# A change to a kernel

A Trainium2 kernel in raw Bass. Each change is traced through the code before it is run; then its result is given, and at the end why.

## The inputs

The reference program's inputs, by name, type and shape:

~~~text
L0_attn_hidden: float32 [4, 1024, 128]
L0_attn_Wk: float32 [32, 128]
L0_attn_Wv: float32 [32, 128]
L0_attn_Wq: float32 [32, 128]
L0_attn_Wo: float32 [128, 32]
L0_attn_ckw: float32 [32, 4]
L0_attn_ckb: float32 [32]
L0_attn_cvw: float32 [32, 4]
L0_attn_cvb: float32 [32]
L0_attn_cqw: float32 [32, 4]
L0_attn_cqb: float32 [32]
L0_attn_mW1: float32 [32, 32]
L0_attn_mW2: float32 [32, 32]
L0_attn_aW: float32 [32, 128]
L0_attn_ab: float32 [32]
L0_attn_eW: float32 [32, 128]
L0_attn_eb: float32 [32]
L0_attn_tW: float32 [32, 128]
L0_attn_tb: float32 [32]
L0_attn_norm_g: float32 [128]
L0_attn_gW: float32 [128, 128]
L0_attn_gb: float32 [128]
L0_ffn_Wqkv: float32 [6, 128, 3072]
L0_ffn_q_scale: float32 [6, 64]
L0_ffn_k_scale: float32 [6, 64]
L0_ffn_Wo: float32 [6, 1024, 128]
L0_ffn_ln_g: float32 [6, 128]
L0_ffn_ln_b: float32 [6, 128]
L0_ffn_W1: float32 [6, 128, 682]
L0_ffn_b1: float32 [6, 682]
L0_ffn_W2: float32 [6, 341, 128]
L0_ffn_b2: float32 [6, 128]
~~~

## The kernel

This version passes the check below. Parts that the changes do not touch are left out, as marked.

~~~python
from contextlib import ExitStack
import numpy as np
import concourse.bass as bass
from concourse import mybir
ALU = mybir.AluOpType
ACT = mybir.ActivationFunctionType
AX = mybir.AxisListType
F32 = mybir.dt.float32
BF16 = mybir.dt.bfloat16
P = 128
LN_EXP = "natural_log_exp_and_others"
SIGMOID = "sigmoid_and_others"
# ... lines 13 to 17 left out
    DH = q_scale.shape[1]
# ... lines 19 to 21 left out
    B = 4
    WIN = P // B
    NW = x_mid.shape[1] // DIM
    S = NW * WIN
# ... lines 26 to 32 left out
        def sb(name, shape, dt=F32):
            return ctx.enter_context(nc.sbuf_tensor(name, shape, dt))
# ... lines 35 to 47 left out
        ident = sb("ident", [P, P])
# ... lines 49 to 70 left out
    (XS, MS, w1, b1c, b2c, qks, ident, ones, spreadb, maskb, R0, R2, b6) = (e[k] for k in (
        "XS", "MS", "w1", "b1c", "b2c", "qks", "ident", "ones", "spreadb", "maskb", "R0", "R2", "b6"))
    DIM, DH, HALF, NW, HC, LAYERS, PAIRS, WIN, B = (e[k] for k in ("DIM", "DH", "HALF", "NW", "HC", "LAYERS", "PAIRS", "WIN", "B"))
# ... lines 74 to 77 left out
        def sb(name, shape, dt=F32):
            return ctx.enter_context(nc.sbuf_tensor(name, shape, dt))
        def sem(name):
            return nc.alloc_semaphore(name)
        X = sb("X0", [P, NW * DIM])
# ... lines 83 to 88 left out
        t_mm = sem("t_mm"); t_lo = sem("t_lo"); t_up = sem("t_up")
        loads(nc, e, dict(X=X, lng=lng, lnb=lnb, b1r=b1r, maskf=maskf, x_in=x_in, s_in=s_in, w1_in=w1_in, m_in=m_in))
        layer_norm(nc, dict(DIM=DIM, NW=NW, x_ready=None), X, None, "mid")
        block = ctx.enter_context(nc.Block())
        banks = [R0[:, 0:512], R0[:, 512:1024], R2[:, 0:512], R2[:, 512:1024]]
# ... lines 94 to 150 left out
    tab, wqkv, wo, w1, w2, b2c, qks, ident, center = (e[k] for k in (
        "tab", "wqkv", "wo", "w1", "w2", "b2c", "qks", "ident", "center"))
    DIM, DH, HALF, LAYERS = (e[k] for k in ("DIM", "DH", "HALF", "LAYERS"))
    X, lng, lnb, b1r, maskf, x_in, s_in, w1_in, m_in = (d[k] for k in (
        "X", "lng", "lnb", "b1r", "maskf", "x_in", "s_in", "w1_in", "m_in"))
# ... lines 156 to 188 left out
        def sb(name, shape, dt=F32):
            return ctx.enter_context(nc.sbuf_tensor(name, shape, dt))
# ... lines 191 to 238 left out
            def link(ins):
                steps[0] += 1
                ins.then_inc(v, 1)
                dve.wait_ge(v, steps[0])
# ... lines 243 to 279 left out
    XS, ident, R0, R2 = (e[k] for k in ("XS", "ident", "R0", "R2"))
# ... lines 281 to 284 left out
        X = ctx.enter_context(nc.sbuf_tensor("X", [P, NW * DIM], F32))
        x_tile = ctx.enter_context(nc.sbuf_tensor("x_tile", [P, 2, P], F32))
        gathered = nc.alloc_semaphore("f_gathered")
        t_mm = nc.alloc_semaphore("f_mm")
        t_ev = nc.alloc_semaphore("f_ev")
        banks = [R0[:, 0:512], R0[:, 512:1024], R2[:, 0:512], R2[:, 512:1024]]
# ... lines 291 to 313 left out
def stream(nc, e):
    (XS, MS, tab, wqkv, wo, w1, w1_now, w2, b1c, b2c, qks, ident, center, ones, spreadb, mask_now, maskb, R0, R2, R4, b6, b7) = (e[k] for k in (
        "XS", "MS", "tab", "wqkv", "wo", "w1", "w1_now", "w2", "b1c", "b2c", "qks", "ident", "center", "ones", "spreadb", "mask_now", "maskb",
        "R0", "R2", "R4", "b6", "b7"))
    DIM, DH, HALF, NW, HC, LAYERS, PAIRS, WIN, HEADS, INNER, TILES, B = (e[k] for k in (
        "DIM", "DH", "HALF", "NW", "HC", "LAYERS", "PAIRS", "WIN", "HEADS", "INNER", "TILES", "B"))
# ... lines 320 to 324 left out
    with ExitStack() as ctx:
        def sb(name, shape, dt=F32):
            return ctx.enter_context(nc.sbuf_tensor(name, shape, dt))
# ... lines 328 to 377 left out
        banks = lambda t: t.rearrange("p (r c k) -> p r c k", r=2, c=PAIRS)
# ... lines 379 to 392 left out
        def here(t, loop):
            return loop or 0 <= t < TILES
        def wait(eng, name, t, loop):
            if loop or t >= 0:
                eng.wait_ge(s[name], t + 1)
# ... lines 398 to 600 left out
        def _(dve):
# ... lines 602 to 623 left out
            def body(n, par, l=None):
# ... lines 625 to 654 left out
                if here(n - 4, l):
# ... lines 656 to 658 left out
                    for c in range(HC):
                        ins = dve.scalar_tensor_tensor(out=activated[:, c, :], in0=b7[:, c * P:(c + 1) * P],
# ... lines 661 to 757 left out
def memory(nc, hidden, proj, cols, mW1T, mW2T, mW2, WoT, gWT, norm_g, gb, mean_in, ident_in, x_mid):
    B, WIN = 4, P // 4
    DIM = gWT.shape[0]
    D = mW1T.shape[0]
    NW = hidden.shape[1] // DIM
    S = NW * WIN
    C = 64
    NC = S // C
    with ExitStack() as ctx:
        def sb(name, shape, dt=F32):
            return ctx.enter_context(nc.sbuf_tensor(name, shape, dt))
        Y = sb("Y", [P, NW * DIM])
        hT = sb("hT", [P, NW, P])
        big = sb("big", [P, 9, S])
# ... lines 772 to 777 stand in the diff
        banks = [first[:, :]] + [p[:, h:h + 512] for p in pairs for h in (0, 512)] + [final[:, :]]
        e = dict(locals())
        e.update(x_ready=None, out=x_mid)
        load_and_norm(nc, e)
        gates(nc, e)
        read = chunks(nc, ctx, e)
        e["RT"] = read
        output(nc, e)
        layer_norm(nc, dict(DIM=DIM, NW=NW, out=x_mid), Y, hidden, "memory")
def load_and_norm(nc, e):
    with ExitStack() as ctx:
        x_in = nc.alloc_semaphore("y_in")
        block = ctx.enter_context(nc.Block())
        @block.sync
        def _(sp):
            sp.dma_start(e["Y"][:, :], e["hidden"]).then_inc(x_in, 16)
# ... lines 794 to 803 stand in the diff
            return ctx.enter_context(nc.sbuf_tensor(name, shape, dt))
        def sem(name):
            return nc.alloc_semaphore(name)
        pw = sb("pw", [P, 6, D])
        cl = sb("cl", [P, 18])
        mean = sb("mean", [P, P])
        sel = sb("sel", [P, B, C])
        PAD = 3
        cin = sb("cin", [P, 3, PAD + S])
        cacc = sb("cacc", [P, 2, S])
        sg = sb("sg", [P, 3, S])
        gm = sb("gm", [P, 3, S])
        inj = sb("inj", [P, 2, S])
        aM = sb("aM", [P, B // 2, S])
        eM = sb("eM", [P, B // 2, S])
        ab = sb("ab", [P, 512])
# ... lines 820 to 826 stand in the diff
        cw = lambda i, j: cl[:, 5 * i + j:5 * i + j + 1]
        @block.sync
        def _(sp):
            sp.dma_start(pw[:, :, :], e["proj"]).then_inc(s["w_in"], 16)
            sp.dma_start(cl[:, :], e["cols"]).then_inc(s["w_in"], 16)
            sp.dma_start(mean[:, :], e["mean_in"]).then_inc(s["w_in"], 16)
        @block.gpsimd
        def _(pool):
# ... lines 835 to 838 left out
            pool.memset(cin[:, :, 0:PAD], 0.0).then_inc(s["pad"], 1)
            pool.memset(inj[:, :, :], 0.0).then_inc(s["pad"], 1)
            for h in range(2):
                t = slice(h * C, (h + 1) * C)
                if h:
                    pool.wait_ge(s["pad"], B + 3)
                pool.tensor_copy(MT[t, :, :].rearrange("p g (c t) -> p (g c) t", t=C),
                                 ident[t, t].unsqueeze(1).to_broadcast([C, B // 2 * NC, C])).then_inc(s["pad"], 1)
# ... lines 847 to 852 stand in the diff
                if g >= 2:
                    pe.wait_ge(s["t_ev"], g - 1)
                for j in range(4):
                    w = 4 * g + j
                    mm = pe.transpose(banks[g % 2][:, j * P:(j + 1) * P], Y[:, w * DIM:(w + 1) * DIM], ident[:, :])
                mm.then_inc(s["t_mm"], 1)
            pe.wait_ge(s["w_in"], 48)
            pe.wait_ge(s["t_ev"], NW // 4)
# ... lines 861 to 880 left out
            for i in range(2):
                for g in range(B // 2):
                    for h in range(H2):
                        pe.wait_ge(s["m_ev"], n - 2)
                        for half in range(2):
                            mm = pe.matmul(banks[5 + n % 3][half * C:(half + 1) * C, :], sel[:, 2 * half + g, :],
# ... lines 887 to 892 stand in the diff
            act.wait_ge(s["w_in"], 48)
            n = 0
            for i in ORDER:
                if i == 5:
                    act.preload_act_table_set(LN_EXP)
                for h in range(H2):
                    src = banks[2 + n % 3][:, :]
# ... lines 900 to 920 left out
            for i in range(3):
                for h in range(H2):
                    act.wait_ge(s["m_mm"], n + 1)
                    act.activation(gm[:, i, 512 * h:512 * h + 512], banks[5 + n % 3][:, :], ACT.Identity,
                                   bias=offset[:, i:i + 1], scale=factor[i]).then_inc(s["m_ev"], 1)
                    n += 1
            for i, dst in ((0, aM), (1, eM)):
                for g in range(B // 2):
                    for h in range(H2):
                        act.wait_ge(s["m_mm"], n + 1)
# ... lines 931 to 936 stand in the diff
            def link(ins):
                steps[0] += 1
                ins.then_inc(s["v"], 1)
                dve.wait_ge(s["v"], steps[0])
            for g in range(NW // 4):
                dve.wait_ge(s["t_mm"], g + 1)
                dve.tensor_copy(hT[:, 4 * g:4 * (g + 1), :].rearrange("p w n -> p (w n)"), banks[g % 2][:, :]).then_inc(s["t_ev"], 1)
            for h in range(H2):
                hs = slice(512 * h, 512 * h + 512)
                dve.wait_ge(s["ex"], 2 * h + 2)
                dve.scalar_tensor_tensor(out=sg[:, 2, hs], in0=sg[:, 2, hs], scalar=0.0, in1=ex[:, :],
                                         op0=ALU.max, op1=ALU.add).then_inc(s["sp"], 1)
            dve.wait_ge(s["p_ev"], 6 * H2)
            dve.wait_ge(s["pad"], B + 1)
# ... lines 951 to 960 stand in the diff
            for i in range(2):
                link(dve.tensor_copy(starts(inj[:, i, :]), starts(gm[:, i, :])))
                link(dve.memset(starts(gm[:, i, :]), 0.0))
            link(dve.memset(starts(aM[:, :, :].rearrange("p b t -> p (b t)")), 0.0))
            link(dve.memset(starts(eM[:, :, :].rearrange("p b t -> p (b t)")), 0.0))
# ... lines 966 to 975 stand in the diff
def release(nc, semaphores):
# ... lines 977 to 1006 stand in the diff
        error_q = sb("error_q", [P, 2, GD])
# ... lines 1008 to 1020 stand in the diff
        block = ctx.enter_context(nc.Block())
        by_g = lambda t: t.rearrange("p (g d) -> p g d", g=G2)
        rows = lambda b: slice(b * D, (b + 1) * D)
        half = lambda b: slice((b // 2) * C, (b // 2 + 1) * C)
        of = lambda b: slice((b % 2) * D, (b % 2 + 1) * D)
        FEATURE, QUERY = banks[0], banks[7]
# ... lines 1027 to 1032 stand in the diff
            body(0, 0)
            body(1, 1)
            with eng.Fori(2, TAIL - 1, 2) as c:
                body(c, 0, True)
                body(c + 1, 1, True)
            for c in range(TAIL, NC + 1):
                body(c, c % 2)
        def wait(eng, name, c, loop=True):
            if loop or c >= 0:
                eng.wait_ge(s[name], c + 1)
        def settled(eng):
            eng.wait_ge(s["momentum_cleared"], 1)
        def here(c, loop):
            return loop or 0 <= c < NC
        def cols(c):
            return bass.ds(c * C, C)
        def last(c):
            return bass.ds(c * C + (C - 1), 1)
        @block.gpsimd
        def _(pool):
            TT = pool.tensor_tensor
# ... lines 1054 to 1087 stand in the diff
                    TT(by_g(error_q[:, par, :]), by_g(error[:, :]), each, ALU.mult).then_inc(s["error_for_queries"], 1)
            drive(pool, body)
        @block.tensor
        def _(pe):
            pe.wait_ge(s["momentum_cleared"], 1)
# ... lines 1093 to 1135 stand in the diff
                        mm = pe.matmul(FEATURE[rows(b), C:2 * C], state[rows(b), par, W2T, 0, :], hidden_t[rows(b), par, :],
                                       start=True, stop=True)
                    mm.then_inc(s["prediction_t_made"], 1)
                    settled(pe)
                    wait(pe, "hidden_ready", c)
                    for b in range(B):
                        mm = pe.matmul(at(TOK, b, D, D), hidden_t[rows(b), par, :], state[rows(b), par, W2T, 0, :],
# ... lines 1143 to 1199 stand in the diff
            for m, src in ((0, e["mW1T"]), (1, e["mW2T"]), (2, e["mW2"])):
                for b in range(B):
# ... lines 1202 to 1318 stand in the diff
def output(nc, e):
    Y, hT, banks, RT = e["Y"], e["hT"], e["banks"], e["RT"]
    B, WIN, DIM, D, NW, S = (e[k] for k in ("B", "WIN", "DIM", "D", "NW", "S"))
    G = 4
    GROUPS = NW // G
    N = G * DIM
    with ExitStack() as ctx:
        def sb(name, shape, dt=F32):
            return ctx.enter_context(nc.sbuf_tensor(name, shape, dt))
        def sem(name):
            return nc.alloc_semaphore(name)
# ... lines 1330 to 1409 left out
def shape_constants(tokens, window, head_dim, batches):
    half = np.arange(0, head_dim, 2, dtype=np.float32)
# ... lines 1412 to 1414 left out
    base = ((half + 0.4 * head_dim) / (1.4 * head_dim)).astype(np.float32)
    power = ((t - tokens // 2) / (window // 2)).astype(np.float32)
    scale = (base[None, :] ** power[:, None]).astype(np.float32)
    inv = np.float32(1.0) / scale
# ... lines 1419 to 1432 left out
    layers, dim, width = W1.shape
# ... lines 1434 to 1449 left out
    hidden = attn("hidden")
# ... lines 1451 to 1454 left out
        hidden=hidden.reshape(batches, windows, window, dim).transpose(0, 2, 1, 3).reshape(P, windows * dim),
        proj=np.stack([attn(n).T for n in ("Wk", "Wv", "Wq", "aW", "eW", "tW")], 1),
        cols=np.tile(np.concatenate([np.concatenate([attn(w), attn(b)[:, None]], 1)
                                     for w, b in (("ckw", "ckb"), ("cvw", "cvb"), ("cqw", "cqb"))]
                                    + [attn(n)[:, None] for n in ("ab", "eb", "tb")], 1), (batches, 1)),
# ... lines 1460 to 1476 left out
~~~

## The check

Each version is built for the chip and then run in the instruction-level simulator with its race detector on. The run must end, and the outputs must be finite and agree with the reference within bounds. A version can fail by a data race, a semaphore race, a deadlock, NaN or inf, wrong values, a read of memory that it has not written, or a refusal by the build. The simulator fills memory that was never written with NaN and refuses most reads of bytes that still belong to an earlier tile.

## Change 1, to the kernel above

~~~diff
--- before.py
+++ after.py
@@ -772,6 +772,10 @@
         ident = sb("m_ident", [P, P])
         MT = sb("MT", [P, B // 2, S])
         E = sb("E", [P, B // 2, S])
+        values_by_token = sb("values_by_token", [P, S])
+        rate = sb("rate", [P, NC, B // 2])
+        keys_norm = sb("keys_norm", [P, NC, B // 2])
+        last_mix = sb("last_mix", [P, NC, B // 2, 2])
         first = ctx.enter_context(nc.psum_tensor("bank0", [P, 512], F32))
         pairs = [ctx.enter_context(nc.psum_tensor(f"pair{i}", [P, 1024], F32)) for i in range(3)]
         final = ctx.enter_context(nc.psum_tensor("bank7", [P, 512], F32))
@@ -794,10 +798,13 @@
             sp.dma_start(e["ident"][:, :], e["ident_in"]).then_inc(x_in, 16)
             sp.wait_ge(x_in, 32)
     layer_norm(nc, dict(DIM=e["DIM"], NW=e["NW"], x_ready=None), e["Y"], None, "start")
-V_, TH, K_, Q_, AQ, BQ, A_, B_, EB = range(9)
+V_, K_, Q_, AQ, BQ, KT, A_, B_, EB = range(9)
 def gates(nc, e):
-    Y, hT, big, ident, MT, E, banks = (e[k] for k in ("Y", "hT", "big", "ident", "MT", "E", "banks"))
+    Y, hT, big, ident, MT, E, banks, pairs = (e[k] for k in ("Y", "hT", "big", "ident", "MT", "E", "banks", "pairs"))
+    values_by_token, rate, keys_norm, last_mix = (e[k] for k in ("values_by_token", "rate", "keys_norm", "last_mix"))
     B, WIN, DIM, D, NW, S, C, NC = (e[k] for k in ("B", "WIN", "DIM", "D", "NW", "S", "C", "NC"))
+    G2 = B // 2
+    GD = G2 * D
     H2 = S // 512
     with ExitStack() as ctx:
         def sb(name, shape, dt=F32):
@@ -820,7 +827,7 @@
         ex = sb("ex", [P, 512])
         offset = sb("offset", [P, 3])
         s = {n: sem("g_" + n) for n in (
-            "w_in pad t_mm t_ev p_mm p_ev m_mm m_ev v abs ex sp conv".split())}
+            "w_in pad t_mm t_ev p_mm p_ev m_mm m_ev v abs ex sp conv mixed k_by_token v_by_token rates_by_token keys_squared rate_ready".split())}
         block = ctx.enter_context(nc.Block())
         ORDER = (3, 4, 5, 0, 1, 2)
         factor, added = (-0.1, 0.9, -0.1), (1.0, 0.05, 0.0)
@@ -847,6 +854,11 @@
             pool.wait_ge(s["pad"], B + 4)
             for i in range(3):
                 pool.memset(offset[:, i:i + 1], added[i]).then_inc(s["pad"], 1)
+            pool.wait_ge(s["rate_ready"], 1)
+            ends = lambda t: t[:, :, :].rearrange("p g (c t) -> p c g t", t=C)[:, :, :, C - 1]
+            for k, mix in ((1, E), (0, MT)):
+                pool.wait_ge(s["mixed"], 2 - k)
+                pool.tensor_tensor(last_mix[:, :, :, k], rate[:, :, :], ends(mix), ALU.mult)
         @block.tensor
         def _(pe):
             for g in range(NW // 4):
@@ -887,6 +899,20 @@
                                            sg[:, i, 512 * h:512 * h + 512], start=True, stop=True)
                         mm.then_inc(s["m_mm"], 1)
                         n += 1
+            def by_token(dst, src, columns, width):
+                for c in range(NC):
+                    for h in range(2):
+                        t = slice(h * C, (h + 1) * C)
+                        mm = pe.matmul(dst[t, c * width:(c + 1) * width], src[t, c * C:(c + 1) * C], ident[t, t][:, columns],
+                                       start=True, stop=True)
+                return mm
+            pe.wait_ge(s["p_ev"], 6 * H2)
+            pe.wait_ge(s["conv"], 1)
+            by_token(pairs[0], big[:, K_, :], slice(0, GD), GD).then_inc(s["k_by_token"], 1)
+            pe.wait_ge(s["conv"], 2)
+            by_token(pairs[1], big[:, V_, :], slice(0, GD), GD).then_inc(s["v_by_token"], 1)
+            pe.wait_ge(s["m_ev"], 3 * H2)
+            by_token(banks[0], gm[:, 2, :], slice(0, GD, D), G2).then_inc(s["rates_by_token"], 1)
         @block.scalar
         def _(act):
             act.preload_act_table_set(SIGMOID)
@@ -931,6 +957,13 @@
                         act.activation(dst[:, g, 512 * h:512 * h + 512], banks[5 + n % 3][:, :], ACT.Identity,
                                        bias=offset[:, i:i + 1], scale=factor[i]).then_inc(s["m_ev"], 1)
                         n += 1
+            act.wait_ge(s["k_by_token"], 1)
+            act.activation(sg[:, 0, :], pairs[0][:, :], ACT.Square).then_inc(s["keys_squared"], 1)
+            act.activation(big[:, KT, :], pairs[0][:, :], ACT.Copy)
+            act.wait_ge(s["rates_by_token"], 1)
+            act.activation(rate[:, :, :].rearrange("p c g -> p (c g)"), banks[0][:, 0:NC * G2], ACT.Copy).then_inc(s["rate_ready"], 1)
+            act.wait_ge(s["v_by_token"], 1)
+            act.activation(values_by_token[:, :], pairs[1][:, :], ACT.Copy)
         @block.vector
         def _(dve):
             steps = [0]
@@ -951,10 +984,12 @@
             link(dve.tensor_scalar(cl[:, 5:10], cl[:, 5:10], 0.2, None, ALU.mult))
             for i, item in ((0, K_), (1, V_), (2, Q_)):
                 link(dve.tensor_scalar(cacc[:, 0, :], cin[:, i, 0:S], cw(i, 0), cw(i, 4), ALU.mult, ALU.add))
-                for j in (1, 2, 3):
-                    dst = big[:, item, :] if j == 3 else cacc[:, j % 2, :]
-                    link(dve.scalar_tensor_tensor(out=dst, in0=cin[:, i, j:j + S], scalar=cw(i, j),
+                for j in (1, 2):
+                    link(dve.scalar_tensor_tensor(out=cacc[:, j % 2, :], in0=cin[:, i, j:j + S], scalar=cw(i, j),
                                                   in1=cacc[:, (j + 1) % 2, :], op0=ALU.mult, op1=ALU.add))
+                dve.scalar_tensor_tensor(out=big[:, item, :], in0=cin[:, i, 3:3 + S], scalar=cw(i, 3),
+                                         in1=cacc[:, 0, :], op0=ALU.mult, op1=ALU.add).then_inc(s["conv"], 1)
+                dve.wait_ge(s["conv"], i + 1)
             dve.wait_ge(s["m_ev"], H2 * (3 + B))
             dve.wait_ge(s["pad"], B + 4)
             starts = lambda t: t.rearrange("p (c t) -> p c t", t=C)[:, :, 0:1]
@@ -966,10 +1001,12 @@
             link(dve.tensor_tensor_scan(big[:, A_, :], gm[:, 0, :], inj[:, 0, :], 0.0, ALU.mult, ALU.add))
             link(dve.tensor_tensor_scan(big[:, EB, :], gm[:, 1, :], inj[:, 1, :], 0.0, ALU.mult, ALU.add))
             link(dve.tensor_tensor_scan(big[:, B_, :], gm[:, 0, :], big[:, EB, :], 0.0, ALU.mult, ALU.add))
-            link(dve.tensor_copy(big[:, TH, :], gm[:, 2, :]))
             fl = lambda t: t.rearrange("p b t -> p (b t)")
-            link(dve.tensor_tensor_scan(fl(E[:, :, :]), fl(eM[:, :, :]), fl(MT[:, :, :]), 0.0, ALU.mult, ALU.add))
-            link(dve.tensor_tensor_scan(fl(MT[:, :, :]), fl(aM[:, :, :]), fl(E[:, :, :]), 0.0, ALU.mult, ALU.add))
+            dve.tensor_tensor_scan(fl(E[:, :, :]), fl(eM[:, :, :]), fl(MT[:, :, :]), 0.0, ALU.mult, ALU.add).then_inc(s["mixed"], 1)
+            dve.wait_ge(s["mixed"], 1)
+            dve.tensor_tensor_scan(fl(MT[:, :, :]), fl(aM[:, :, :]), fl(E[:, :, :]), 0.0, ALU.mult, ALU.add).then_inc(s["mixed"], 1)
+            dve.wait_ge(s["keys_squared"], 1)
+            dve.tensor_reduce(keys_norm[:, :, :].rearrange("p c g -> p (c g)"), sg[:, 0, :].rearrange("p (x d) -> p x d", d=D), AX.X, ALU.add)
             link(dve.tensor_tensor(big[:, AQ, :], big[:, Q_, :], big[:, A_, :], ALU.mult))
             link(dve.tensor_tensor(big[:, BQ, :], big[:, Q_, :], big[:, B_, :], ALU.mult))
     release(nc, s)
@@ -977,30 +1014,30 @@
     nc.clear_and_free_semaphores(list(semaphores.values()))
     nc.all_engine_barrier()
 def chunks(nc, ctx0, e):
-    big, ident, MT, E, banks, pairs = (e[k] for k in ("big", "ident", "MT", "E", "banks", "pairs"))
+    big, MT, E, banks, pairs, values_by_token, rate, keys_norm, last_mix = (e[k] for k in (
+        "big", "MT", "E", "banks", "pairs", "values_by_token", "rate", "keys_norm", "last_mix"))
     B, D, S, C, NC = (e[k] for k in ("B", "D", "S", "C", "NC"))
     RT = ctx0.enter_context(nc.sbuf_tensor("RT", [P, S], F32))
     G2 = B // 2
     GD = G2 * D
+    KEYS, QUERIES, QUERIES_A, QUERIES_B, KEYS_BY_TOKEN = range(5)
     with ExitStack() as ctx:
         def sb(name, shape, dt=F32):
             return ctx.enter_context(nc.sbuf_tensor(name, shape, dt))
-        staged = sb("staged", [P, 2, 6, C])
-        by_token = sb("by_token", [P, 2, 3, GD])
+        staged = sb("staged", [P, 2, 5, C])
         state = sb("state", [P, 2, 3, 2, D])
         base = sb("base", [P, 3, 2, D])
         momentum_in_w = sb("momentum_in_w", [P, 3, D])
         sigmoid_t = sb("sigmoid_t", [P, C])
         hidden_t = sb("hidden_t", [P, 2, C])
         error_t = sb("error_t", [P, C])
-        sigmoid, hidden, hidden_sq, hidden_sigmoid, hidden_plus_sigmoid, slope, keys_sq, error, dz, error_scratch, dz_scratch = (
-            sb(n, [P, GD]) for n in ("sigmoid", "hidden", "hidden_sq", "hidden_sigmoid", "hidden_plus_sigmoid", "slope", "keys_sq",
+        sigmoid, hidden, hidden_sq, hidden_sigmoid, hidden_plus_sigmoid, slope, error, dz, error_scratch, dz_scratch = (
+            sb(n, [P, GD]) for n in ("sigmoid", "hidden", "hidden_sq", "hidden_sigmoid", "hidden_plus_sigmoid", "slope",
                                      "error", "dz", "error_scratch", "dz_scratch"))
-        hidden_norm, error_part, dz_part, grad_sum, grad_sq, grad_log, grad_inv, weight = (
-            sb(n, [P, G2]) for n in ("hidden_norm", "error_part", "dz_part", "grad_sum", "grad_sq", "grad_log", "grad_inv", "weight"))
-        keys_norm = sb("keys_norm", [P, 2, G2])
-        last_mix = sb("last_mix", [P, 2, G2, 2])
-        weights = sb("weights", [P, G2, 2])
+        hidden_norm, error_part, dz_part, grad_sq, grad_log, grad_inv, weight = (
+            sb(n, [P, G2]) for n in ("hidden_norm", "error_part", "dz_part", "grad_sq", "grad_log", "grad_inv", "weight"))
+        dz_mix = sb("dz_mix", [P, G2, 2, D])
+        error_mix = sb("error_mix", [P, G2, 2, D])
         dz_w = sb("dz_w", [P, G2, 2, D])
         error_w = sb("error_w", [P, G2, 2, D])
         dz_q = sb("dz_q", [P, 2, GD])
@@ -1008,13 +1045,13 @@
         kq_weighted = sb("kq_weighted", [P, G2, C])
         hq_weighted = sb("hq_weighted", [P, G2, C])
         sigmoid_q, hidden_q, hidden_qa, hidden_qb = (sb(n, [P, C]) for n in ("sigmoid_q", "hidden_q", "hidden_qa", "hidden_qb"))
-        names = ("momentum_cleared state_loaded products_issued rows_staged tokens_transposed tokens_in_sbuf "
+        names = ("momentum_cleared state_loaded products_issued rows_staged "
                  "z_t_made z_made sigmoid_t_ready sigmoid_ready hidden_t_ready hidden_ready "
                  "keys_by_queries keys_by_queries_weighted prediction_t_made prediction_made error_t_ready error_ready "
-                 "dhidden_made slope_product slope_sum slope_ready hidden_squared hidden_norm_ready keys_squared keys_norm_ready "
-                 "error_part_ready dz_ready dz_part_ready grad_summed grad_clamped grad_logged grad_rnorm "
-                 "last_mix_ready weights_ready weight_ready dz_weighted error_weighted dz_for_queries error_for_queries "
-                 "momentum_part base_ready w1_update_made update_made w1_updated state_updated "
+                 "dhidden_made slope_product slope_sum slope_ready hidden_norm_ready "
+                 "error_part_ready dz_ready dz_part_ready grad_summed grad_logged grad_rnorm "
+                 "dz_mixed error_mixed weight_ready dz_weighted error_weighted dz_for_queries error_for_queries "
+                 "momentum_part momentum_base base_ready w1_update_made update_made w1_updated state_updated "
                  "query_z_made query_sigmoid query_hidden query_hidden_a query_hidden_b "
                  "hidden_by_queries hidden_by_queries_weighted read_made read_in_sbuf").split()
         s = {n: nc.alloc_semaphore("c_" + n) for n in names}
@@ -1027,6 +1064,7 @@
         TOK, DH, KQ = pairs
         both = lambda pair, o, n: pair[:, :].rearrange("p (g x) -> p g x", g=G2)[:, :, o:o + n]
         at = lambda pair, b, o, n: pair[half(b), 512 * (b % 2) + o:512 * (b % 2) + o + n]
+        READ = 512 + 2 * C
         TAIL = NC - 2
         def drive(eng, body):
             body(-1, 1)
@@ -1054,34 +1092,30 @@
             pool.memset(state[:, 0, :, 1, :], 0.0).then_inc(s["momentum_cleared"], 1)
             def body(c, par, loop=False):
                 n, R = c + 1, c - 1
-                if here(n, loop):
-                    wait(pool, "query_z_made", n - 2, loop)
-                    pool.tensor_copy(staged[:, 1 - par, :, :], big[:, V_:BQ + 1, cols(n)]).then_inc(s["rows_staged"], 1)
-                if here(R, loop):
-                    wait(pool, "query_hidden", R)
-                    wait(pool, "read_made", R - 1, loop)
-                    TT(hidden_qa[:, :], hidden_q[:, :], big[:, A_, cols(R)], ALU.mult).then_inc(s["query_hidden_a"], 1)
-                    TT(hidden_qb[:, :], hidden_q[:, :], big[:, B_, cols(R)], ALU.mult).then_inc(s["query_hidden_b"], 1)
                 if here(c, loop):
+                    wait(pool, "state_updated", c - 1, loop)
+                    pool.tensor_scalar(momentum_in_w[:, :, :], state[:, par, :, 1, :], big[:, B_, last(c)], None, ALU.mult).then_inc(s["momentum_part"], 1)
+                    wait(pool, "dz_ready", c - 1, loop)
                     wait(pool, "hidden_ready", c)
-                    wait(pool, "hidden_norm_ready", c - 1, loop)
-                    TT(hidden_sq[:, :], hidden[:, :], hidden[:, :], ALU.mult).then_inc(s["hidden_squared"], 1)
-                    wait(pool, "dz_ready", c - 1, loop)
                     TT(hidden_sigmoid[:, :], hidden[:, :], sigmoid[:, :], ALU.mult).then_inc(s["slope_product"], 1)
                     TT(hidden_plus_sigmoid[:, :], hidden[:, :], sigmoid[:, :], ALU.add).then_inc(s["slope_sum"], 1)
                     wait(pool, "slope_product", c)
                     wait(pool, "slope_sum", c)
                     TT(slope[:, :], hidden_plus_sigmoid[:, :], hidden_sigmoid[:, :], ALU.subtract).then_inc(s["slope_ready"], 1)
+                if here(R, loop):
+                    wait(pool, "read_made", R - 1, loop)
+                    wait(pool, "query_hidden", R)
+                    TT(hidden_qa[:, :], hidden_q[:, :], big[:, A_, cols(R)], ALU.mult).then_inc(s["query_hidden_a"], 1)
+                    TT(hidden_qb[:, :], hidden_q[:, :], big[:, B_, cols(R)], ALU.mult).then_inc(s["query_hidden_b"], 1)
+                if here(c, loop):
+                    pool.tensor_scalar(base[:, :, 1, :], state[:, par, :, 1, :], big[:, EB, last(c)], None, ALU.mult).then_inc(s["momentum_base"], 1)
                 if here(n, loop):
-                    wait(pool, "tokens_in_sbuf", n)
-                    wait(pool, "keys_norm_ready", n - 1, loop)
-                    TT(keys_sq[:, :], by_token[:, 1 - par, 2, :], by_token[:, 1 - par, 2, :], ALU.mult).then_inc(s["keys_squared"], 1)
-                    rate = by_g(by_token[:, 1 - par, 1, :])[:, :, 0:1]
-                    TT(last_mix[:, 1 - par, :, 0:1], rate, MT[:, :, last(n)], ALU.mult).then_inc(s["last_mix_ready"], 1)
-                    TT(last_mix[:, 1 - par, :, 1:2], rate, E[:, :, last(n)], ALU.mult).then_inc(s["last_mix_ready"], 1)
+                    wait(pool, "query_z_made", n - 2, loop)
+                    wait(pool, "w1_update_made", n - 2, loop)
+                    pool.tensor_copy(staged[:, 1 - par, :, :], big[:, K_:KT + 1, cols(n)]).then_inc(s["rows_staged"], 1)
                 if here(c, loop):
+                    wait(pool, "query_z_made", c - 2, loop)
                     wait(pool, "weight_ready", c)
-                    wait(pool, "query_z_made", c - 2, loop)
                     each = weight[:, :].unsqueeze(2).to_broadcast([P, G2, D])
                     TT(by_g(dz_q[:, par, :]), by_g(dz[:, :]), each, ALU.mult).then_inc(s["dz_for_queries"], 1)
                     wait(pool, "read_made", c - 2, loop)
@@ -1093,43 +1127,33 @@
             pe.wait_ge(s["state_loaded"], 16 * 3 * B)
             W1T, W2T, W2 = range(3)
             def body(c, par, loop=False):
-                n, R, rp = c + 1, c - 1, 1 - par
+                R, rp = c - 1, 1 - par
                 if here(c, loop):
                     wait(pe, "rows_staged", c)
                     wait(pe, "w1_updated", c - 1, loop)
                     pe.sem_inc(s["products_issued"], 1)
                     for b in range(B):
-                        mm = pe.matmul(FEATURE[rows(b), 0:C], state[rows(b), par, W1T, 0, :], staged[rows(b), par, K_, :],
+                        mm = pe.matmul(FEATURE[rows(b), 0:C], state[rows(b), par, W1T, 0, :], staged[rows(b), par, KEYS, :],
                                        start=True, stop=True)
                     mm.then_inc(s["z_t_made"], 1)
                     for b in range(B):
-                        mm = pe.matmul(at(TOK, b, 0, D), staged[rows(b), par, K_, :], state[rows(b), par, W1T, 0, :],
+                        mm = pe.matmul(at(TOK, b, 0, D), staged[rows(b), par, KEYS, :], state[rows(b), par, W1T, 0, :],
                                        start=True, stop=True)
                     mm.then_inc(s["z_made"], 1)
+                if here(R, loop):
+                    settled(pe)
+                    wait(pe, "dz_for_queries", R)
+                    for b in range(B):
+                        mm = pe.matmul(QUERY[rows(b), 0:C], dz_q[half(b), rp, of(b)], kq_weighted[half(b), b % 2, :],
+                                       start=False, stop=True)
+                    mm.then_inc(s["query_z_made"], 1)
+                if here(c, loop):
                     settled(pe)
                     wait(pe, "state_updated", c - 1, loop)
                     for b in range(B):
-                        mm = pe.matmul(at(KQ, b, 0, C), staged[rows(b), par, K_, :], staged[rows(b), par, Q_, :],
+                        mm = pe.matmul(at(KQ, b, 0, C), staged[rows(b), par, KEYS, :], staged[rows(b), par, QUERIES, :],
                                        start=True, stop=True)
                     mm.then_inc(s["keys_by_queries"], 1)
-                if here(n, loop):
-                    wait(pe, "rows_staged", n)
-                    wait(pe, "tokens_in_sbuf", n - 1, loop)
-                    wait(pe, "query_hidden", R, loop)
-                    pe.sem_inc(s["products_issued"], 1)
-                    for i in range(3):
-                        for h in range(2):
-                            t = slice(h * C, (h + 1) * C)
-                            mm = pe.matmul(QUERY[t, P + i * GD:P + (i + 1) * GD], staged[t, 1 - par, i, :], ident[t, t], start=True, stop=True)
-                    mm.then_inc(s["tokens_transposed"], 1)
-                if here(R, loop):
-                    settled(pe)
-                    wait(pe, "query_hidden", R)
-                    wait(pe, "read_in_sbuf", R - 1, loop)
-                    for b in range(B):
-                        mm = pe.matmul(at(DH, b, C, C), hidden_t[rows(b), rp, :], hidden_q[rows(b), :], start=True, stop=True)
-                    mm.then_inc(s["hidden_by_queries"], 1)
-                if here(c, loop):
                     wait(pe, "hidden_t_ready", c)
                     pe.sem_inc(s["products_issued"], 1)
                     for b in range(B):
@@ -1143,57 +1167,58 @@
                                        start=True, stop=True)
                     mm.then_inc(s["prediction_made"], 1)
                     settled(pe)
+                    wait(pe, "read_in_sbuf", c - 2, loop)
                     wait(pe, "error_t_ready", c)
-                    wait(pe, "hidden_by_queries_weighted", R, loop)
                     for b in range(B):
                         mm = pe.matmul(at(DH, b, 0, D), error_t[rows(b), :], state[rows(b), par, W2, 0, :], start=True, stop=True)
                     mm.then_inc(s["dhidden_made"], 1)
-                    if here(n, loop):
-                        wait(pe, "tokens_in_sbuf", n)
+                if here(R, loop):
+                    settled(pe)
+                    if here(c, loop):
+                        wait(pe, "keys_by_queries_weighted", c)
+                    else:
+                        wait(pe, "state_updated", R)
+                    wait(pe, "query_hidden", R)
+                    for b in range(B):
+                        mm = pe.matmul(at(KQ, b, C, C), hidden_t[rows(b), rp, :], hidden_q[rows(b), :], start=True, stop=True)
+                    mm.then_inc(s["hidden_by_queries"], 1)
+                if here(c, loop):
                     pe.sem_inc(s["products_issued"], 1)
                     for b in range(B):
-                        pe.matmul(QUERY[rows(b), 0:C], state[rows(b), par, W1T, 0, :], staged[rows(b), par, AQ, :], start=True, stop=False)
-                        pe.matmul(QUERY[rows(b), 0:C], state[rows(b), par, W1T, 1, :], staged[rows(b), par, BQ, :], start=False, stop=False)
+                        pe.matmul(QUERY[rows(b), 0:C], state[rows(b), par, W1T, 0, :], staged[rows(b), par, QUERIES_A, :], start=True, stop=False)
+                        pe.matmul(QUERY[rows(b), 0:C], state[rows(b), par, W1T, 1, :], staged[rows(b), par, QUERIES_B, :], start=False, stop=False)
                 if here(R, loop):
                     if here(c, loop):
                         wait(pe, "dz_ready", c)
                     wait(pe, "query_hidden_a", R)
                     wait(pe, "query_hidden_b", R)
+                    pe.sem_inc(s["products_issued"], 1)
+                    for b in range(B):
+                        pe.matmul(DH[rows(b), READ:READ + C], state[rows(b), rp, W2T, 0, :], hidden_qa[rows(b), :], start=True, stop=False)
+                        pe.matmul(DH[rows(b), READ:READ + C], state[rows(b), rp, W2T, 1, :], hidden_qb[rows(b), :], start=False, stop=False)
+                    settled(pe)
+                    wait(pe, "error_for_queries", R)
                     wait(pe, "hidden_by_queries_weighted", R)
-                    wait(pe, "error_for_queries", R)
-                    pe.sem_inc(s["products_issued"], 1)
-                    o = 512 + 2 * C
-                    for b in range(B):
-                        pe.matmul(DH[rows(b), o:o + C], state[rows(b), rp, W2T, 0, :], hidden_qa[rows(b), :], start=True, stop=False)
-                        pe.matmul(DH[rows(b), o:o + C], state[rows(b), rp, W2T, 1, :], hidden_qb[rows(b), :], start=False, stop=False)
-                    for b in range(B):
-                        mm = pe.matmul(DH[rows(b), o:o + C], error_q[half(b), rp, of(b)], hq_weighted[half(b), b % 2, :],
+                    for b in range(B):
+                        mm = pe.matmul(DH[rows(b), READ:READ + C], error_q[half(b), rp, of(b)], hq_weighted[half(b), b % 2, :],
                                        start=False, stop=True)
                     mm.then_inc(s["read_made"], 1)
                 if here(c, loop):
                     settled(pe)
                     wait(pe, "dz_weighted", c)
                     for b in range(B):
-                        mm = pe.matmul(FEATURE[rows(b), 2 * C:2 * C + 2 * D], by_token[half(b), par, 2, of(b)],
+                        mm = pe.matmul(FEATURE[rows(b), 2 * C:2 * C + 2 * D], staged[half(b), par, KEYS_BY_TOKEN, of(b)],
                                        dz_w[half(b), b % 2, :, :].rearrange("p k d -> p (k d)"), start=True, stop=True)
                     mm.then_inc(s["w1_update_made"], 1)
                     settled(pe)
                     wait(pe, "error_weighted", c)
-                    wait(pe, "keys_by_queries_weighted", c)
-                    o = 512 + 2 * C
-                    for b in range(B):
-                        pe.matmul(KQ[rows(b), o:o + 2 * D], hidden[half(b), of(b)],
+                    for b in range(B):
+                        pe.matmul(KQ[rows(b), READ:READ + 2 * D], hidden[half(b), of(b)],
                                   error_w[half(b), b % 2, :, :].rearrange("p k d -> p (k d)"), start=True, stop=True)
                         for k in range(2):
-                            mm = pe.matmul(KQ[rows(b), o + (2 + k) * D:o + (3 + k) * D], error_w[half(b), b % 2, k, :],
+                            mm = pe.matmul(KQ[rows(b), READ + (2 + k) * D:READ + (3 + k) * D], error_w[half(b), b % 2, k, :],
                                            hidden[half(b), of(b)], start=True, stop=True)
                     mm.then_inc(s["update_made"], 1)
-                    settled(pe)
-                    wait(pe, "dz_for_queries", c)
-                    for b in range(B):
-                        mm = pe.matmul(QUERY[rows(b), 0:C], dz_q[half(b), par, of(b)], kq_weighted[half(b), b % 2, :],
-                                       start=False, stop=True)
-                    mm.then_inc(s["query_z_made"], 1)
             drive(pe, body)
         @block.scalar
         def _(act):
@@ -1202,117 +1227,115 @@
                     act.dma_start(state[rows(b), 0, m, 0, :], src).then_inc(s["state_loaded"], 16)
             act.preload_act_table_set(SIGMOID)
             def body(c, par, loop=False):
-                n, R = c + 1, c - 1
+                R = c - 1
                 if here(c, loop):
                     wait(act, "z_t_made", c)
                     act.activation(sigmoid_t[:, :], FEATURE[:, 0:C], ACT.Sigmoid).then_inc(s["sigmoid_t_ready"], 1)
+                    wait(act, "slope_ready", c - 1, loop)
                     wait(act, "z_made", c)
-                    wait(act, "slope_ready", c - 1, loop)
                     act.activation(by_g(sigmoid[:, :]), both(TOK, 0, D), ACT.Sigmoid).then_inc(s["sigmoid_ready"], 1)
-                if here(n, loop):
-                    wait(act, "tokens_transposed", n)
-                    wait(act, "update_made", n - 2, loop)
-                    act.activation(by_token[:, 1 - par, :, :].rearrange("p i x -> p (i x)"), QUERY[:, P:P + 3 * GD], ACT.Copy).then_inc(s["tokens_in_sbuf"], 1)
+                if here(R, loop):
+                    wait(act, "query_z_made", R)
+                    act.activation(sigmoid_q[:, :], QUERY[:, 0:C], ACT.Sigmoid).then_inc(s["query_sigmoid"], 1)
                 if here(c, loop):
+                    wait(act, "error_part_ready", c - 1, loop)
+                    wait(act, "hidden_ready", c)
+                    for g in range(G2):
+                        d = slice(g * D, (g + 1) * D)
+                        ins = act.activation(hidden_sq[:, d], hidden[:, d], ACT.Square, accum_out=hidden_norm[:, g:g + 1])
+                    ins.then_inc(s["hidden_norm_ready"], 1)
                     act.preload_act_table_set(LN_EXP)
-                    wait(act, "grad_clamped", c)
+                    wait(act, "grad_summed", c)
                     act.activation(grad_log[:, :], grad_sq[:, :], ACT.Ln).then_inc(s["grad_logged"], 1)
+                    wait(act, "weight_ready", c - 1, loop)
                     wait(act, "grad_logged", c)
-                    wait(act, "weight_ready", c - 1, loop)
                     act.activation(grad_inv[:, :], grad_log[:, :], ACT.Exp, scale=-0.5).then_inc(s["grad_rnorm"], 1)
                     act.preload_act_table_set(SIGMOID)
                 if here(R, loop):
                     wait(act, "read_made", R)
-                    act.activation(RT[:, cols(R)], DH[:, 512 + 2 * C:512 + 3 * C], ACT.Copy).then_inc(s["read_in_sbuf"], 1)
-                if here(c, loop):
-                    wait(act, "query_z_made", c)
-                    act.activation(sigmoid_q[:, :], QUERY[:, 0:C], ACT.Sigmoid).then_inc(s["query_sigmoid"], 1)
+                    act.activation(RT[:, cols(R)], DH[:, READ:READ + C], ACT.Copy).then_inc(s["read_in_sbuf"], 1)
             drive(act, body)
         @block.vector
         def _(dve):
             TT = dve.tensor_tensor
             STT = dve.scalar_tensor_tensor
             def body(c, par, loop=False):
-                n, R = c + 1, c - 1
+                R = c - 1
                 if here(c, loop):
+                    wait(dve, "hidden_by_queries", c - 2, loop)
                     wait(dve, "sigmoid_t_ready", c)
-                    wait(dve, "hidden_by_queries", c - 2, loop)
                     TT(hidden_t[:, par, :], FEATURE[:, 0:C], sigmoid_t[:, :], ALU.mult).then_inc(s["hidden_t_ready"], 1)
                     wait(dve, "sigmoid_ready", c)
-                    wait(dve, "hidden_squared", c - 1, loop)
                     TT(by_g(hidden[:, :]), both(TOK, 0, D), by_g(sigmoid[:, :]), ALU.mult).then_inc(s["hidden_ready"], 1)
-                if here(R, loop):
-                    wait(dve, "hidden_by_queries", R)
-                    wait(dve, "read_made", R - 1, loop)
-                    TT(hq_weighted[:, :, :], both(DH, C, C), MT[:, :, cols(R)], ALU.mult).then_inc(s["hidden_by_queries_weighted"], 1)
-                if here(c, loop):
+                    wait(dve, "query_z_made", c - 1, loop)
+                    wait(dve, "keys_by_queries", c)
+                    TT(kq_weighted[:, :, :], both(KQ, 0, C), MT[:, :, cols(c)], ALU.mult).then_inc(s["keys_by_queries_weighted"], 1)
                     wait(dve, "prediction_t_made", c)
                     STT(out=error_t[:, :], in0=FEATURE[:, C:2 * C], scalar=0.2, in1=big[:, V_, cols(c)],
                         op0=ALU.mult, op1=ALU.subtract).then_inc(s["error_t_ready"], 1)
+                if here(R, loop):
+                    wait(dve, "query_hidden_a", R - 1, loop)
+                    wait(dve, "query_hidden_b", R - 1, loop)
+                    wait(dve, "query_sigmoid", R)
+                    TT(hidden_q[:, :], QUERY[:, 0:C], sigmoid_q[:, :], ALU.mult).then_inc(s["query_hidden"], 1)
+                if here(c, loop):
+                    wait(dve, "error_for_queries", c - 1, loop)
                     wait(dve, "prediction_made", c)
-                    wait(dve, "tokens_in_sbuf", c)
-                    wait(dve, "error_for_queries", c - 1, loop)
-                    STT(out=by_g(error[:, :]), in0=both(TOK, D, D), scalar=0.2, in1=by_g(by_token[:, par, 0, :]),
+                    STT(out=by_g(error[:, :]), in0=both(TOK, D, D), scalar=0.2, in1=by_g(values_by_token[:, cols(c)]),
                         op0=ALU.mult, op1=ALU.subtract).then_inc(s["error_ready"], 1)
-                    wait(dve, "hidden_squared", c)
-                    dve.tensor_reduce(hidden_norm[:, :], by_g(hidden_sq[:, :]), AX.X, ALU.add).then_inc(s["hidden_norm_ready"], 1)
+                    wait(dve, "hidden_norm_ready", c)
                     wait(dve, "error_ready", c)
-                    wait(dve, "hidden_norm_ready", c)
                     for g in range(G2):
                         d = slice(g * D, (g + 1) * D)
                         ins = STT(out=error_scratch[:, d], in0=error[:, d], scalar=hidden_norm[:, g:g + 1], in1=error[:, d],
                                   op0=ALU.mult, op1=ALU.mult, accum_out=error_part[:, g:g + 1])
                     ins.then_inc(s["error_part_ready"], 1)
+                    wait(dve, "dz_for_queries", c - 1, loop)
+                    wait(dve, "slope_ready", c)
                     wait(dve, "dhidden_made", c)
-                    wait(dve, "slope_ready", c)
-                    wait(dve, "dz_for_queries", c - 1, loop)
                     TT(by_g(dz[:, :]), both(DH, 0, D), by_g(slope[:, :]), ALU.mult).then_inc(s["dz_ready"], 1)
                     wait(dve, "dz_ready", c)
-                    wait(dve, "keys_norm_ready", c)
                     for g in range(G2):
                         d = slice(g * D, (g + 1) * D)
-                        ins = STT(out=dz_scratch[:, d], in0=dz[:, d], scalar=keys_norm[:, par, g:g + 1], in1=dz[:, d],
+                        ins = STT(out=dz_scratch[:, d], in0=dz[:, d], scalar=keys_norm[:, c_ds(c), g], in1=dz[:, d],
                                   op0=ALU.mult, op1=ALU.mult, accum_out=dz_part[:, g:g + 1])
                     ins.then_inc(s["dz_part_ready"], 1)
                     wait(dve, "error_part_ready", c)
                     wait(dve, "dz_part_ready", c)
-                    TT(grad_sum[:, :], dz_part[:, :], error_part[:, :], ALU.add).then_inc(s["grad_summed"], 1)
-                    wait(dve, "grad_summed", c)
-                    dve.tensor_scalar(grad_sq[:, :], grad_sum[:, :], 1e-12, None, ALU.max).then_inc(s["grad_clamped"], 1)
-                    wait(dve, "keys_by_queries", c)
-                    wait(dve, "query_z_made", c - 1, loop)
-                    TT(kq_weighted[:, :, :], both(KQ, 0, C), MT[:, :, cols(c)], ALU.mult).then_inc(s["keys_by_queries_weighted"], 1)
-                    wait(dve, "state_updated", c - 1, loop)
-                    dve.tensor_scalar(momentum_in_w[:, :, :], state[:, par, :, 1, :], big[:, B_, last(c)], None, ALU.mult).then_inc(s["momentum_part"], 1)
-                    dve.tensor_scalar(base[:, :, 1, :], state[:, par, :, 1, :], big[:, EB, last(c)], None, ALU.mult)
+                    STT(out=grad_sq[:, :], in0=dz_part[:, :], scalar=1e-12, in1=error_part[:, :],
+                        op0=ALU.max, op1=ALU.add).then_inc(s["grad_summed"], 1)
+                    mix = last_mix[:, c_ds(c), :, :].rearrange("p c g k -> p (c g) k").unsqueeze(3).to_broadcast([P, G2, 2, D])
+                    TT(dz_mix[:, :, :, :], by_g(dz[:, :]).unsqueeze(2).to_broadcast([P, G2, 2, D]), mix, ALU.mult).then_inc(s["dz_mixed"], 1)
+                if here(R, loop):
+                    wait(dve, "read_made", R - 1, loop)
+                    wait(dve, "hidden_by_queries", R)
+                    TT(hq_weighted[:, :, :], both(KQ, C, C), MT[:, :, cols(R)], ALU.mult).then_inc(s["hidden_by_queries_weighted"], 1)
+                if here(c, loop):
+                    inv = grad_inv[:, :].unsqueeze(2).to_broadcast([P, G2, 2 * D])
+                    flat = lambda t: t[:, :, :, :].rearrange("p g k d -> p g (k d)")
+                    wait(dve, "dz_mixed", c)
+                    wait(dve, "grad_rnorm", c)
+                    STT(out=flat(dz_w), in0=inv, scalar=1.0, in1=flat(dz_mix),
+                        op0=ALU.min, op1=ALU.mult).then_inc(s["dz_weighted"], 1)
+                    TT(error_mix[:, :, :, :], by_g(error[:, :]).unsqueeze(2).to_broadcast([P, G2, 2, D]), mix, ALU.mult).then_inc(s["error_mixed"], 1)
+                    wait(dve, "error_mixed", c)
+                    STT(out=flat(error_w), in0=inv, scalar=1.0, in1=flat(error_mix),
+                        op0=ALU.min, op1=ALU.mult).then_inc(s["error_weighted"], 1)
                     wait(dve, "momentum_part", c)
+                    wait(dve, "momentum_base", c)
                     STT(out=base[:, :, 0, :], in0=state[:, par, :, 0, :], scalar=big[:, A_, last(c)], in1=momentum_in_w[:, :, :],
                         op0=ALU.mult, op1=ALU.add).then_inc(s["base_ready"], 1)
-                    wait(dve, "grad_rnorm", c)
-                    wait(dve, "last_mix_ready", 2 * c + 1)
-                    STT(out=weights[:, :, :], in0=grad_inv[:, :].unsqueeze(2).to_broadcast([P, G2, 2]), scalar=1.0,
-                        in1=last_mix[:, par, :, :], op0=ALU.min, op1=ALU.mult).then_inc(s["weights_ready"], 1)
-                    wait(dve, "weights_ready", c)
-                    each = weights[:, :, :].unsqueeze(3).to_broadcast([P, G2, 2, D])
-                    TT(dz_w[:, :, :, :], by_g(dz[:, :]).unsqueeze(2).to_broadcast([P, G2, 2, D]), each, ALU.mult).then_inc(s["dz_weighted"], 1)
-                    TT(error_w[:, :, :, :], by_g(error[:, :]).unsqueeze(2).to_broadcast([P, G2, 2, D]), each, ALU.mult).then_inc(s["error_weighted"], 1)
-                    STT(out=weight[:, :], in0=grad_inv[:, :], scalar=1.0, in1=by_g(by_token[:, par, 1, :])[:, :, 0],
-                        op0=ALU.min, op1=ALU.mult).then_inc(s["weight_ready"], 1)
-                if here(n, loop):
-                    wait(dve, "keys_squared", n)
-                    dve.tensor_reduce(keys_norm[:, 1 - par, :], by_g(keys_sq[:, :]), AX.X, ALU.add).then_inc(s["keys_norm_ready"], 1)
-                if here(c, loop):
+                    wait(dve, "base_ready", c)
                     wait(dve, "w1_update_made", c)
-                    wait(dve, "base_ready", c)
                     TT(state[:, 1 - par, 0, :, :], base[:, 0, :, :], FEATURE[:, 2 * C:2 * C + 2 * D].rearrange("p (k d) -> p k d", k=2),
                        ALU.add).then_inc(s["w1_updated"], 1)
+                    STT(out=weight[:, :], in0=grad_inv[:, :], scalar=1.0, in1=rate[:, c_ds(c), :].rearrange("p c g -> p (c g)"),
+                        op0=ALU.min, op1=ALU.mult).then_inc(s["weight_ready"], 1)
                     wait(dve, "update_made", c)
                     TT(state[:, 1 - par, 1:3, :, :], base[:, 1:3, :, :],
-                       KQ[:, 512 + 2 * C:512 + 2 * C + 4 * D].rearrange("p (i k d) -> p i k d", i=2, k=2), ALU.add).then_inc(s["state_updated"], 1)
-                    wait(dve, "query_sigmoid", c)
-                    wait(dve, "query_hidden_a", c - 1, loop)
-                    wait(dve, "query_hidden_b", c - 1, loop)
-                    TT(hidden_q[:, :], QUERY[:, 0:C], sigmoid_q[:, :], ALU.mult).then_inc(s["query_hidden"], 1)
+                       KQ[:, READ:READ + 4 * D].rearrange("p (i k d) -> p i k d", i=2, k=2), ALU.add).then_inc(s["state_updated"], 1)
+            def c_ds(c):
+                return bass.ds(c, 1)
             drive(dve, body)
     release(nc, s)
     return RT
~~~

### Trace

1. The diff in order.
 - `memory`: four SBUF tensors that outlive `gates` (`values_by_token`, `rate`, `keys_norm`, `last_mix`).
 - Index line: nine slots of `big` renumbered; `TH` goes, `KT` enters at 5.
 - `gates` names: six new semaphores, and `conv` gains printed uses.
 - `gates` Pool: two `last_mix` products.
 - `gates` PE: three `by_token` passes into `pairs[0]`, `pairs[1]`, `banks[0]`.
 - `gates` ACT: four activations.
 - `gates` DVE: the last tap increments `conv`, the scans increment `mixed`, a reduce makes `keys_norm`.
 - `chunks` buffers: `staged` has five rows; `by_token`, `weights`, `keys_sq` go; `dz_mix`, `error_mix` come.
 - `chunks` Pool: `momentum_in_w` and `base[:, :, 1, :]` move here from DVE.
 - `chunks` PE: the `dz_q` query products move to the next trip, and `hidden_by_queries` moves from `DH` to `KQ`.
 - `chunks` ACT: Square with `accum_out`; `sigmoid_q` moves to trip R.
 - `chunks` DVE: reordered, with the mix applied before the norm.

2. Shapes. C=64, and `rows(b)` with four batches gives D=32, GD=64. The 512 halves with pairs of 1024 fit S=1024, NC=16, H2=2. `big[:, K_:KT + 1]` is rows 1 to 5, five rows, matching `staged`. `KT` chunk c holds 64 features of 64 tokens in each partition half, so `staged[half(b), par, KEYS_BY_TOKEN, of(b)]` is a [64, 32] stationary operand. `slice(0, GD, D)` picks two identity columns, so rates fill 16*2=32 columns of bank 0, exactly what ACT reads.

3. Do the `by_token` products meet a reader of their banks? `pairs[0]` is banks 1 and 2, `pairs[1]` is 3 and 4. PE waits on `p_ev` 12 and earlier on all of `t_ev`; remaining ACT reads are on banks 5 to 7. Each product is one `start=True` matmul within one bank, so bit clearing harms no sum. `gm[:, 2, :]` is covered by `m_ev` 6, the six gm activations. Unseen lines could also use `conv`; they are left out, and DVE's own lines show only the three new increments.

4. Does `sg[:, 0, :]` get overwritten under a PE read? Square waits for `k_by_token`, which comes after every `m_mm` matmul, and the Trainium skill's TensorE page says matmuls complete in program order. Closed.

5. Waits in `gates`. DVE finishes the three taps before `m_ev` 14; PE needs `conv` 1 and 2; ACT needs PE; DVE then needs `keys_squared`. Pool needs `rate_ready`, then `mixed` 1 for E and 2 for MT. No cycle. The taps use `cacc` 0, 1, 0, and the final one reads 0. The last Pool and ACT writes carry no increment; `release` and its `all_engine_barrier` stand between them and `chunks`. Whether block exit drains engines is not shown, so this stays a small doubt.

6. PSUM in `chunks`.
 - KQ: keys at trip c wait `state_updated` c-1; `hidden_by_queries` waits `keys_by_queries_weighted` c; the update follows `hidden_by_queries_weighted`.
 - QUERY: the new group at c follows `query_hidden` R, and its third term is added at trip c+1 with nothing else starting in that bank.
 - FEATURE: z_t waits `w1_updated` c-1, and the update is behind `error_t_ready`.

7. DH at the last trip: c=16 skips the `read_in_sbuf` wait, yet `READ` is written for R=15. Could ACT still be reading R=14? PE waits `query_hidden` 15, which needs `query_sigmoid` 15. ACT issues that after the RT copy for 14, and the skill's PSUM page gives ScalarE as strict FIFO. The write is covered.

8. SBUF slots. `staged` for n waits `w1_update_made` n-2, after every earlier read on PE. `hidden_t` waits `hidden_by_queries` c-2. `kq_weighted` waits `query_z_made` c-1. `hidden` is rewritten after DVE saw `hidden_norm_ready`, `slope_ready` and `update_made`. `error` and `dz` wait for Pool's query products. `grad_inv` waits `weight_ready` c-1. These hold.

9. Trip order for a hang. At c=1, PE needs `dz_for_queries` 0, which Pool makes at the end of trip 0 after `weight_ready` 0. Pool at c=1 needs `query_hidden` 0, behind `query_z_made` 0. `staged` for 2 needs `query_z_made` 0 and `w1_update_made` 0. In a middle trip c=8, `read_made` 7 needs `error_for_queries` 7 from trip 7. No cycle.

10. New reads of `state` on Pool. The writer for slot 0 momentum is `pool.memset(state[:, 0, :, 1, :], 0.0).then_inc(s["momentum_cleared"], 1)`. The first reader is now `pool.tensor_scalar(momentum_in_w[:, :, :], state[:, par, :, 1, :], ...)` at c=0, par=0: the same bytes. What orders them? Trip -1 runs only the `n` block: `query_z_made` and `w1_update_made` at -2 are skipped (not loop, negative), then the `staged` copy issues. In trip 0, `wait(pool, "state_updated", c - 1, loop)` is c-1=-1, skipped. The tensor_scalar is issued with no wait since the memset.

11. Is an earlier wait transitive? Pool's `hidden_ready` 0 wait would serve, since PE waited `momentum_cleared`; but it stands after the tensor_scalar. So it covers `momentum_base`, not `momentum_part`. In the old code DVE did this read after `wait(dve, "keys_by_queries", c)`, behind PE's wait, so the move removed the order.

12. Does Pool's queue order suffice? The skill's GPSIMD page says consecutive Pool instructions are not a barrier between cores; it states the stale read for partitions of a different core, and here each core reads its own partitions. It does call queues FIFO, which is issue order. A write's completion is signalled by its semaphore, and this same Pool stream waits on its own results before reading them: `wait(pool, "slope_product", c)` and `wait(pool, "slope_sum", c)`. By that standard the memset read lacks its wait. One intervening copy carries no ordering. From c=1 on, `state_updated` c-1 is waited.

13. Operands. `keys_norm[:, c_ds(c), g]` is [P, 1]; `mix` merges a size-1 chunk axis into G2=2 and broadcasts to [P, 2, 2, 32]. `grad_sq` is max(dz_part, 1e-12) plus a non-negative sum, so Ln stays finite. Pool touches no PSUM.

14. Weighing. The unordered pair, memset then `momentum_in_w` at c=0, occurs on every run, before any output exists. The block-exit doubt of step 5 ranks lower, as does `accum_out` on Square. The forecast is a data race on `state`, with a real chance that the detector accepts Pool's own order.

Verdict before the run: it fails with a data race (chance of passing: 36 in 100).

### Result

The version failed with a data race.

~~~text
RaceCondition: Single-core race (core 0)
READ(state) without proper synchronization with prior op WRITE(state) which is Pool instruction #19, but this READ is only synchronized with Pool instructions through #18.
Prior Instruction I-670 :  PL Memset out=[dt.float32@state_set+32:[[384, 128], [64, 3], [1, 32]]] mode=Const constant=0  update:S[c_momentum_cleared]++1
Current Instruction I-672 :  PL TensorScalarPtr out=[dt.float32@momentum_in_w_set:[[96, 128], [1, 96]]] in=[dt.float32@state_set+32:[[384, 128], [64, 3], [1, 32]], dt.float32@big_set+7231:[[9216, 128], [1, 1]]] op0=AluOpType.mult reverse0=False op1=AluOpType.bypass reverse1=False apply_transpose=False is_tensor_scalar_addr=False is_scalar_tensor_tensor=False is_tensor_tensor_scan=False negate_second_output=False  update:S[c_momentum_part]++1
~~~

## Trying a fix

Step 10 found this fault: the message's WRITE is I-670, the Pool memset with `c_momentum_cleared`, Pool instruction #19; its READ is I-672, the first `momentum_in_w` product, synchronized only through #18. One Pool wait on `momentum_cleared` after the memset covers that product and `base` too.

~~~diff
--- before.py
+++ after.py
@@ -1091,4 +1091,5 @@
             TT = pool.tensor_tensor
             pool.memset(state[:, 0, :, 1, :], 0.0).then_inc(s["momentum_cleared"], 1)
+            pool.wait_ge(s["momentum_cleared"], 1)
             def body(c, par, loop=False):
                 n, R = c + 1, c - 1
~~~

The memset completes before any Pool `body` instruction, so the read at c=0 is ordered; later trips wait on `state_updated`. The wait needs only Pool's own increment, so it adds no cycle, count or space. The last `gates` writes on Pool lie at or before #18, which the message calls synchronized. What remains is a fault the early stop hid, perhaps in the reordered loop, the `accum_out` squares or the numbers; the traced waits hold, so a pass is likelier. Chance of passing: 80 in 100.

The patched version passed the check.

The pass confirms that ordering the memset before Pool's first read of `state` is enough for the check, and it settles nothing about a chip, where the patched version was not run. The patch cures the fault. Standing before trip -1, the wait also holds back the first `staged` copy, which does not touch `state`. The later `base` read needs no second wait.

## Why change 1 failed

The rule comes from the message: in this check a Pool read of what Pool wrote, with no barrier between the two, needs a wait that covers the write or an explicit drain. Before the change DVE made this read behind `keys_by_queries`, which PE raises after its own `momentum_cleared` wait.

For the chip: memset and read both start at partition 0 and cover 128 partitions, so each core reads what it wrote itself. The GPSIMD page gives stale reads across cores, which is another case. Harm is unclear.

The trace in hindsight. The forecast was right. Steps 10 and 11 decided it. Step 12 took the need for a wait from Pool's own `slope_product` and `slope_sum` waits, an inference that the message confirms. The attribution of FIFO queues to the GPSIMD page in step 12 is wrong: the rule that GpSimdE's queue is strict FIFO stands on the PSUM page. The forecast does not rest on it. Step 1 is wrong that nine slots of `big` are renumbered: `V_`, `A_`, `B_` and `EB` keep 0, 6, 7 and 8; only `K_`, `Q_`, `AQ` and `BQ` move, and `KT` takes 5. Nothing in the forecast rests on that either.

The failing run settles that the checker does not accept Pool's own order. The patched version keeps the block exit of step 5 and the `accum_out` Square of step 14, so the check accepts both; that settles nothing about the chip. Step 3 left possible unseen uses of `conv` open, and the pass shows no failure from them.

To carry over. When a read moves to the engine that initialised its operand, check the first trip: where a loop wait is skipped for a negative index and no other wait, drain or barrier covers the initial memset, the read has no order after it, and Pool's own issue order does not replace these in this checker.
